# A change to a kernel

A Trainium2 kernel in Tile. Each change is traced through the code before it is run; then its result is given, and at the end why.

## The kernel

This version passes the check below. Parts that the changes do not touch are left out, as marked.

~~~python
from contextlib import ExitStack
from itertools import groupby
import concourse.bass as bass
import concourse.tile as tile
from concourse import mybir
from concourse._compat import with_exitstack
F32 = mybir.dt.float32
BF16 = mybir.dt.bfloat16
U8 = mybir.dt.uint8
U32 = mybir.dt.uint32
I32 = mybir.dt.int32
AF = mybir.ActivationFunctionType
ALU = mybir.AluOpType
AX = mybir.AxisListType
P = 128
B = 8
S = 128
D = 256
NC = D // P
T = B * S
# ... lines 21 to 27 left out
C_ID, C_LE, C_GT, C_CAUS, C_BO16, C_ONES = 0, 128, 256, 384, 512, 640
C_HM16, C_HM8, C_IOTA, C_COST, C_FREQ, C_NST = 768, 776, 792, 800, 808, 812
# ... lines 30 to 34 left out
def mm(nc, out, pairs):
    for i, (lhsT, rhs) in enumerate(pairs):
        nc.tensor.matmul(out, lhsT, rhs, start=(i == 0), stop=(i == len(pairs) - 1))
class Ctx:
    def __init__(self, nc, tc, a):
        self.nc, self.tc, self.a = nc, tc, a
        self.turn = 0
    def evac(self, out, in_):
        self.turn += 1
        if self.turn % 2:
            self.nc.scalar.copy(out, in_)
        else:
            self.nc.vector.tensor_copy(out, in_)
    def psum(self, shape, dtype, tag, bufs):
        if self.scores:
            tag, bufs = (tag, self.scores[tag]) if tag in self.scores else ("tr", self.scores["tr"])
        return self.ps.tile(list(shape), dtype, tag=tag, name=f"ps_{tag}", bufs=bufs)
    def mmt(self, shape=(P, 512), dtype=F32):
        return self.psum(shape, dtype, "mm", 4)
    def trt(self, shape=(P, 4, P), dtype=F32):
        return self.psum(shape, dtype, "tr", 2)
    def ot(self, shape=(P, D)):
        return self.psum(shape, F32, "o", 2)
    def pot(self):
        return self.psum((P, 4, P), F32, "po", 1)
    def banks(self, scores=None):
        self.bank.close()
        self.turn += 1
        self.scores = scores
        self.ps = self.bank.enter_context(
            self.tc.tile_pool(name=f"ps{self.turn}", bufs=2, space=bass.MemoryType.PSUM, reuse_waits="tile")
# ... lines 66 to 68 left out
    def weights(self, pack, rows=None):
        nc = self.nc
        w = self.wp.tile([P, W_COLS], F32, tag="w", name="w", bufs=2)
        if pack.shape[0] == P:
            nc.sync.dma_start(w[:, 0 : pack.shape[1]], pack)
        else:
            nc.sync.dma_start(w[:, 0 : pack.shape[0]], pack.partition_broadcast(P))
        if rows is not None:
            m = rows.shape[0]
            r = self.wp.tile([P, R_COLS], F32, tag="r", name="r", bufs=2)
            nc.sync.dma_start(r[:, 0:m], rows.partition_broadcast(P))
            return w, r
        return w
    def exp_table(self, keep=True):
        ins = self.nc.scalar.preload_act_table_set("natural_log_exp_and_others")
# ... lines 84 to 96 stand in the diff
        return w
    def norm(self, bias=None):
        nc, x = self.nc, self.x
        stats = self.sm.tile([P, B, 6], F32, name="ln_stats")
        mv = self.sm.tile([P, B, 2], F32, name="ln_mv")
        rstd = self.sm.tile([P, B], F32, name="ln_rstd")
        for b in range(B):
            nc.vector.bn_stats(stats[:, b, :], x[:, b, :])
            nc.vector.bn_aggr(mv[:, b, :], stats[:, b, :])
        var = self.sm.tile([P, B], F32, name="ln_var")
        nc.vector.tensor_scalar(var, mv[:, :, 1], 1e-05, None, ALU.add)
        self.exp_table()
        self.rsqrt(rstd, var)
        xn = self.xp.tile([P, B, D], F32, name="xn", bufs=1)
        xnT = self.xp.tile([P, NC, T], F32, name="xnT", bufs=1)
        for b in range(B):
            nc.vector.tensor_scalar(
                xn[:, b, :], x[:, b, :], mv[:, b, 0:1], rstd[:, b : b + 1], ALU.subtract, ALU.mult
            )
            if bias is not None:
                nc.gpsimd.tensor_tensor(x[:, b, :], x[:, b, :], bias, ALU.add)
        for g in range(2):
            for c in range(NC):
                pt = self.trt()
                for j in range(4):
                    nc.tensor.transpose(pt[:, j, :], xn[:, 4 * g + j, c * P : (c + 1) * P], self.ident)
                self.evac(xnT[:, c, g * 512 : (g + 1) * 512], pt.rearrange("p j t -> p (j t)"))
        return xn, xnT
    def add_x(self, b, y):
        self.nc.vector.tensor_tensor(self.x[:, b, :], y, self.x[:, b, :], ALU.add)
def tok(b):
    return slice(b * S, (b + 1) * S)
def scores(k, psc, q, kb):
    for r in range(4):
        rows = slice(32 * r, 32 * r + 32)
        rhs = kb[rows]
        n = rhs.shape[1] * rhs.shape[2]
        k.nc.tensor.matmul(psc(r, n), q[rows], rhs, start=True, stop=True)
# ... lines 135 to 138 left out
        pt = k.trt()
# ... lines 140 to 142 left out
def l0_attn(k):
# ... lines 144 to 148 left out
    _, xnT = k.norm(bp)
    H, HD = 16, 16
    with k.tc.tile_pool(name="l0a", bufs=2) as wk_:
        qT = wk_.tile([P, NC, T], F32, name="qT", bufs=1)
        kb = wk_.tile([P, NC, 2, T], F32, name="kb", bufs=1)
# ... lines 154 to 160 left out
        for g in range(2):
            ts_ = slice(g * 512, (g + 1) * 512)
            for o in range(NC):
                pm = k.mmt()
                mm(nc, pm, [(wq[:, c, o * P : (o + 1) * P], xnT[:, c, ts_]) for c in range(NC)])
                nc.scalar.activation(qT[:, o, ts_], pm, AF.Identity, bias=bq[:, o : o + 1])
                pm = k.mmt()
                mm(nc, pm, [(wk[:, c, o * P : (o + 1) * P], xnT[:, c, ts_]) for c in range(NC)])
                nc.scalar.activation(
                    kb[:, o, 0, ts_], pm, AF.Identity, bias=bkm[:, o, 0:1], scale=k.m16[:, 0:1]
# ... lines 171 to 174 left out
        for b in range(B):
            pv = k.ot()
            mm(nc, pv, [(xnT[:, c, tok(b)], wv[:, c, :]) for c in range(NC)])
            for o in range(NC):
                cs = slice(o * P, (o + 1) * P)
                nc.vector.tensor_tensor(
                    va[:, b, 2 * o : 2 * o + 2, :, 0:HD].rearrange("p j r d -> p r j d"),
                    pv[:, cs].rearrange("p (r j d) -> p r j d", r=4, d=HD),
                    bv[:, cs].rearrange("p (r j d) -> p r j d", r=4, d=HD),
                    ALU.add,
                )
        caus = k.c[:, C_CAUS : C_CAUS + P].unsqueeze(1).to_broadcast([P, H, P])
        k.banks({"tr": 2, "po": 1, "o": 1})
# ... lines 188 to 193 stand in the diff
            s = S_[b] = wk_.tile([P, 4, 4, P], F32, name="s", bufs=4)
            sv = s.rearrange("p r g t -> p (r g) t")
            nc.vector.tensor_tensor(sv, psc.rearrange("p r (g t) -> p (r g) t", t=P), caus, ALU.add)
        def less_max(b):
            sv = S_[b].rearrange("p r g t -> p (r g) t")
            mx = k.sm.tile([P, H], F32, name="mx")
            nc.vector.tensor_reduce(mx, sv, AX.X, ALU.max)
            nc.gpsimd.tensor_tensor(sv, sv, mx.unsqueeze(2).to_broadcast([P, H, P]), ALU.subtract)
        def values(b):
            po = PO[b] = k.pot()
            def use(g, pT):
# ... lines 205 to 209 left out
        def exp(b):
            sf = S_[b].rearrange("p r g t -> p (r g t)")
            nc.scalar.activation(sf, sf, AF.Exp, scale=HD**-0.5)
        def copied(b):
            OS[b] = back(k, wk_, PO[b])
        def turn(b):
            PB[b] = back_turned(k, OS[b])
        def divided(b):
            pb = PB[b].rearrange("p g (r e) -> p g r e", e=32)
            rec = k.sm.tile([P, 4, 4], F32, name="rec")
            nc.vector.reciprocal(rec, pb[:, :, :, HD])
# ... lines 221 to 229 left out
        def project(b):
            ov = OB[b].rearrange("p o r j d -> p (o r j d)").rearrange("p (t s) -> p s t", s=2)
            py = PY[b] = k.ot()
            mm(nc, py, [(ov[:, s_, :], wp[:, s_, :]) for s_ in range(2)])
        in_step(
            k, B,
            (3, copied), (3, turn), (0, score), (3, divided), (0, less_max),
# ... lines 237 to 249 left out
def all_turned(k, wk_, src, copies):
    out = []
    for g in range(4):
        pt = k.trt()
        for r in range(4):
            k.nc.tensor.transpose(pt[:, r, :], src(g)[:, r, :], k.ident)
        out.append(wk_.tile([P, 4, P], F32, name="pT", bufs=5))
# ... lines 257 to 267 left out
def in_step(k, n, *stages):
    with k.tc.manual_schedule():
        for t in range(n + max(lag for lag, _ in stages)):
            for lag, f in stages:
                if 0 <= t - lag < n:
                    f(t - lag)
def l0_xattn(k):
# ... lines 275 to 279 left out
    _, xnT = k.norm(r[:, 0:256])
    H, HD = 32, 8
    with k.tc.tile_pool(name="l0x", bufs=2) as wk_, ExitStack() as inner:
        pr = inner.enter_context(k.tc.tile_pool(name="l0xp", bufs=2))
# ... lines 284 to 301 left out
        qT = wk_.tile([P, NC, T], F32, name="qT", bufs=1)
# ... lines 303 to 357 left out
        wk_ = inner.enter_context(k.tc.tile_pool(name="l0xa", bufs=2, reuse_waits="tile"))
        k.banks({"tr": 3, "po": 1})
        SC, PT = {}, {}
        S_, PO, OS, PB, OB, OT, PY = {}, {}, {}, {}, {}, {}, {}
# ... lines 362 to 374 left out
        def score(u):
# ... lines 376 to 388 left out
        def turn_p(u):
# ... lines 390 to 405 left out
        def last(f):
            return lambda u: f(u // NC) if u % NC else None
        def copied(b):
            OS[b] = back(k, wk_, PO[b])
        def turn(b):
            PB[b] = back_turned(k, OS[b])
# ... lines 412 to 439 left out
def l0_ffn(k):
# ... lines 441 to 444 left out
    with k.tc.tile_pool(name="l0f", bufs=2) as wk_:
# ... lines 446 to 461 left out
        wg, wv = (wb[:, m, :].rearrange("p (c n) -> p c n", c=NC) for m in range(2))
        wo = wb[:, 2, :].rearrange("p (c n) -> p c n", c=8)
        for _ in range(4):
            next(pieces)
        x = k.x
        stats = k.sm.tile([P, B, 6], F32, name="ln_stats")
        mv = k.sm.tile([P, B, 2], F32, name="ln_mv")
        rstd = k.sm.tile([P, B], F32, name="ln_rstd")
# ... lines 470 to 474 left out
        xn = k.xp.tile([P, B, D], F32, name="xn", bufs=1)
# ... lines 476 to 484 left out
        nc.vector.tensor_reduce(gx, xn, AX.X, ALU.max, apply_absolute_value=True)
# ... lines 486 to 502 left out
        for b in range(B):
# ... lines 504 to 533 left out
            py = k.ot()
            mm(nc, py, [(hT[:, c, :], wo[:, c, :]) for c in range(8)])
            nc.vector.scalar_tensor_tensor(x[:, b, :], py, gh, x[:, b, :], ALU.mult, ALU.add)
def l1_attn(k):
# ... lines 538 to 541 left out
    H, HD = 16, 16
    with k.tc.tile_pool(name="l1a", bufs=2) as wk_:
# ... lines 544 to 551 left out
        _, xnT = k.norm()
        G = 4
        for b0 in range(0, B, G):
# ... lines 555 to 590 left out
            for i in range(G):
                zT = wk_.tile([P, NC, P], F32, name="zT")
                turned(k, z[:, i, :], lambda g0, m: zT, NC)
                py = k.ot()
                mm(nc, py, [(zT[:, c, :], wof[:, c, :]) for c in range(NC)])
                k.add_x(b0 + i, py)
def folds(k, pool):
# ... lines 598 to 613 left out
    for name, to, wv_at, wo_at, kv in (("p4", k.wvo1, 1536, 2048, KV_ALL), ("p10", k.wvo3, 1280, 1536, KV_HALF)):
        n = max(kv) + 1
        for hg in range(4):
# ... lines 617 to 621 left out
            for g in range(2):
# ... lines 623 to 626 left out
                at = 4 * hg + 2 * g
# ... lines 628 to 641 left out
class Heads:
    def __init__(self, k, wk_, wvo):
        self.k, self.wk, self.wvo = k, wk_, wvo
        self.p, self.pT, self.uT, self.po = {}, {}, {}, {}
    def bank(self, tag, shape=(P, 4, P), bufs=1):
        return self.k.ps.tile(list(shape), F32, tag=tag, name="ps_" + tag, bufs=bufs)
    def sbuf(self, name, bufs=1):
        return self.wk.tile([P, 4, P], F32, name=name, bufs=bufs)
    def turn_p(self, u):
        k = self.k
        pt = self.bank("tr", bufs=2)
        p = self.p.pop(u)
        for j in range(4):
            k.nc.tensor.transpose(pt[:, j, :], p[:, j, :], k.ident)
        self.pT[u] = self.sbuf("pT")
        k.nc.scalar.copy(self.pT[u], pt)
    def mix(self, u):
        k = self.k
        pu = self.bank("u")
        mm(k.nc, pu, [(k.cx[:, u // 4, :], self.pT.pop(u))])
        self.uT[u] = self.sbuf("uT", 2)
        k.nc.scalar.copy(self.uT[u], pu)
    def output(self, u):
        k = self.k
        b, hg = divmod(u, 4)
        if hg == 0:
            self.po[b] = self.bank("o", (P, D), 2)
        uT = self.uT.pop(u)
# ... lines 670 to 673 left out
        if hg == 3:
            k.add_x(b, self.po.pop(b))
def l1_xattn(k):
    nc, a = k.nc, k.a
    HD = 128
# ... lines 679 to 681 left out
    nc.vector.tensor_tensor(gqk, g2[:, 0:1], g2[:, 1:2], ALU.mult)
    with (
        k.tc.tile_pool(name="l1x", bufs=2, reuse_waits="tile") as wk_,
        k.tc.tile_pool(name="l1xw", bufs=1, reuse_waits="tile") as wp,
    ):
        wvo = wp.tile([P, 16, D], F32, name="wvo")
        wkk = wp.tile([P, 4, 512], F32, name="wkk")
        wq = wp.tile([P, 4, NC, 512], F32, name="wq")
        for hg in range(4):
            nc.sync.dma_start(wq[:, hg].rearrange("p c n -> p (c n)"), a["p4"][hg][:, 0:1024])
        for hg in range(4):
# ... lines 693 to 698 stand in the diff
        Q, K, R, QN, KN, QT, KT, SC = ({} for _ in range(8))
        def queries(u):
            b, hg = divmod(u, 4)
            Q[u] = h.bank("q")
            mm(nc, Q[u], [(xnT[:, c, tok(b)], wq[:, hg, c, :]) for c in range(NC)])
        def keys(u):
            b, hg = divmod(u, 4)
            K[u] = h.bank("k")
            mm(nc, K[u], [(k.ctxT[:, b, :], wkk[:, hg, :])])
        def squares(u, of, n):
            if n == 0:
                R[u] = k.sm.tile([P, 2, 4], F32, name="rqk", bufs=3)
            sq = h.sbuf("sq", 2)
            nc.scalar.activation(sq, of[u], AF.Square)
            nc.vector.tensor_reduce(R[u][:, n, :], sq, AX.X, ALU.add)
        def norms(u):
            x = R.pop(u).rearrange("p n j -> p (n j)")
            nc.vector.tensor_scalar(x, x, 1.0 / HD, 1e-05, ALU.mult, ALU.add)
            r = k.sm.tile([P, 2, 4], F32, name="rqk1")
            k.rsqrt(r.rearrange("p n j -> p (n j)"), x)
            for n, (src, dst, name) in enumerate(((Q, QN, "qn"), (K, KN, "kn"))):
                dst[u] = h.sbuf(name)
                nc.vector.tensor_tensor(
                    dst[u], src.pop(u), r[:, n, :].unsqueeze(2).to_broadcast([P, 4, P]), ALU.mult
                )
        def turn(u, src, dst, name):
            pt = h.bank("tr", bufs=2)
            t = src.pop(u)
            for j in range(4):
                nc.tensor.transpose(pt[:, j, :], t[:, j, :], k.ident)
            dst[u] = h.sbuf(name)
            if src is QN:
                nc.scalar.copy(dst[u], pt)
            else:
                nc.scalar.activation(dst[u], pt, AF.Copy, scale=gqk)
        def score(u):
            SC[u] = h.bank("sc")
            for j in range(4):
                mm(nc, SC[u][:, j, :], [(QT[u][:, j, :], KT[u][:, j, :])])
            del QT[u], KT[u]
        def soften(u):
            psc = SC.pop(u)
            mx = k.sm.tile([P, 4], F32, name="mx")
            nc.vector.tensor_reduce(mx, psc, AX.X, ALU.max)
            s = h.p[u] = h.sbuf("s", 3)
            nc.vector.tensor_tensor(s, psc, mx.unsqueeze(2).to_broadcast([P, 4, P]), ALU.subtract)
            nc.scalar.activation(s, s, AF.Exp, scale=HD**-0.5)
            sums = k.sm.tile([P, 4], F32, name="sums")
# ... lines 747 to 757 stand in the diff
    top = k.sm.tile([P, B, 8], F32, name="top")
    idx = k.sm.tile([P, B, 8], U32, name="idx")
    idf = k.sm.tile([P, B, 8], F32, name="idf")
    for b in range(B):
        nc.vector.max(top[:, b, :], probs[:, b, :])
        nc.vector.max_index(idx[:, b, :], top[:, b, :], probs[:, b, :])
    nc.vector.tensor_copy(idf, idx)
    iota = k.c[:, C_IOTA : C_IOTA + 8].unsqueeze(1).to_broadcast([P, B, 8])
    hots = []
    for n in range(2):
        hot = k.sm.tile([P, B, 8], F32, name=f"hot{n}")
        nc.vector.tensor_tensor(hot, iota, idf[:, :, n].unsqueeze(2).to_broadcast([P, B, 8]), ALU.is_equal)
        hots.append(hot)
    return top, hots
def softmax_small(k, lg, probs):
    nc = k.nc
    n = lg.shape[2]
    mx = k.sm.tile([P, B], F32, name="gmx")
    nc.vector.tensor_reduce(mx, lg, AX.X, ALU.max)
    nc.vector.tensor_tensor(lg, lg, mx.unsqueeze(2).to_broadcast([P, B, n]), ALU.subtract)
    nc.scalar.activation(lg, lg, AF.Exp)
    nc.vector.tensor_reduce(mx, lg, AX.X, ALU.add)
    nc.vector.reciprocal(mx, mx)
    nc.vector.tensor_tensor(probs, lg, mx.unsqueeze(2).to_broadcast([P, B, n]), ALU.mult)
# ... lines 782 to 787 stand in the diff
        w = k.moe.tile([P, MOE_COLS], F32, name=f"moe{n}", bufs=1)
        for e in range(EXPERTS):
# ... lines 790 to 863 stand in the diff
    w1, w3 = k.moe_w or moe_weights(k)
    with k.tc.tile_pool(name="l1f", bufs=2, reuse_waits="tile") as wk_:
# ... lines 866 to 906 stand in the diff
        def up(i):
            at = WH[i] = nc.tensor.value_load(whose[0:1, i : i + 1], min_val=0, max_val=(E - 1) * 1024)
            xT = XT.pop(i)
            p1 = bank("h1", (P, I), 2)
            mm(nc, p1, [(xT[:, c, :], w1[:, bass.ds(at + c * I, I)]) for c in range(NC)])
            sl = wk_.tile([P, I], F32, name="sl")
            nc.scalar.activation(sl, p1, AF.Silu)
            p3 = bank("h3", (P, I), 2)
            mm(nc, p3, [(xT[:, c, :], w3[:, bass.ds(at + c * I, I)]) for c in range(NC)])
            H[i] = wk_.tile([P, 4, P], F32, name="h")
            nc.vector.tensor_tensor(H[i].rearrange("p c t -> p (c t)"), p3, sl, ALU.mult)
        def turn(i):
            pt = bank("t", (P, 4, P))
            h = H.pop(i)
            for c in range(4):
                nc.tensor.transpose(pt[:, c, :], h[:, c, :], k.ident)
            HT[i] = wk_.tile([P, 4, P], F32, name="hT")
            nc.scalar.copy(HT[i], pt)
        def down(i):
            at = WH.pop(i)
# ... lines 927 to 948 stand in the diff
    wqkv = w[:, 0:1536].rearrange("p (c n) -> p c n", c=NC)
    wo = w[:, 1536:2048].rearrange("p (c n) -> p c n", c=NC)
    dp = w[:, 2048:2050]
    _, xnT = k.norm()
    with k.tc.tile_pool(name="l2a", bufs=2) as wk_:
        dec = k.sm.tile([P, 2], F32, name="dec")
        nc.scalar.activation(dec, dp, AF.Exp, scale=-1.0)
        nc.vector.tensor_scalar(dec, dec, 1.0, None, ALU.add)
        nc.vector.reciprocal(dec, dec)
        dt_ = wk_.tile([P, NC, B, S], F32, name="dect", bufs=1)
        nst = k.c[:, C_NST : C_NST + S].unsqueeze(1).to_broadcast([P, B, S])
        for o in range(NC):
            nc.vector.tensor_scalar(dt_[:, o, :, :], nst, dec[:, o : o + 1], None, ALU.mult)
        qT = wk_.tile([P, NC, T], F32, name="qT", bufs=1)
        kT = wk_.tile([P, NC, T], F32, name="kT", bufs=1)
        kvT = wk_.tile([P, NC, T], F32, name="kvT", bufs=1)
        for o in range(NC):
            for g in range(2):
                ts_ = slice(g * 512, (g + 1) * 512)
                for n, dst in ((0, qT), (1, kT), (2, kvT)):
                    pm = k.mmt()
                    cs = slice(n * D + o * P, n * D + (o + 1) * P)
                    mm(nc, pm, [(wqkv[:, c, cs], xnT[:, c, ts_]) for c in range(NC)])
                    if n < 2:
                        t = wk_.tile([P, 512], F32, name="t")
                        nc.vector.tensor_scalar(t, pm, 0.0, None, ALU.min)
                        nc.scalar.activation(t, t, AF.Exp)
                        nc.vector.scalar_tensor_tensor(dst[:, o, ts_], pm, 0.0, t, ALU.max, ALU.add)
                    else:
                        nc.vector.tensor_tensor(dst[:, o, ts_], pm, kT[:, o, ts_], ALU.mult)
            rkv = wk_.tile([P, T], F32, name="rkv")
            rks = wk_.tile([P, T], F32, name="rks")
            dd = dt_[:, o, :, :].rearrange("p b s -> p (b s)")
            nc.vector.tensor_tensor_scan(rkv, dd, kvT[:, o, :], 0.0, ALU.mult, ALU.add)
            nc.vector.tensor_tensor_scan(rks, dd, kT[:, o, :], 0.0, ALU.mult, ALU.add)
            nc.gpsimd.tensor_tensor(rks, rks, qT[:, o, :], ALU.mult)
            nc.gpsimd.tensor_tensor(rkv, rkv, qT[:, o, :], ALU.mult)
            for g in range(2):
                ts_ = slice(g * 512, (g + 1) * 512)
                pd = k.mmt()
# ... lines 989 to 993 left out
        for b in range(B):
            py = k.ot()
            mm(nc, py, [(qT[:, c, tok(b)], wo[:, c, :]) for c in range(NC)])
            k.add_x(b, py)
def l2_xattn(k):
# ... lines 999 to 1006 left out
    _, xnT = k.norm(bo)
    H, HD, G = 16, 16, 4
    with k.tc.tile_pool(name="l2x", bufs=2) as wk_, ExitStack() as inner:
        pr = inner.enter_context(k.tc.tile_pool(name="l2xp", bufs=2))
# ... lines 1011 to 1031 left out
        qT = wk_.tile([P, NC, T], F32, name="qT", bufs=1)
# ... lines 1033 to 1073 left out
        wk_ = inner.enter_context(k.tc.tile_pool(name="l2xa", bufs=2, reuse_waits="tile"))
        parts = ((0, SM), (SM, S))
        k.banks({"tr": 2, "po": 2})
        SC, PT = {}, {}
        S_, PO, OS, OB, OT, PY = {}, {}, {}, {}, {}, {}
        act, dve = nc.scalar.copy, nc.vector.tensor_copy
        def score(b):
# ... lines 1081 to 1097 left out
        def turn_p(b):
# ... lines 1099 to 1143 left out
def l2_ffn(k):
    nc, a = k.nc, k.a
    E, R = 6, 16
# ... lines 1147 to 1154 left out
    _, xnT = k.norm(bb)
    pl = k.ot((P, B, E))
    for b in range(B):
        mm(nc, pl[:, b, :], [(xnT[:, c, tok(b)], wr[:, c, :]) for c in range(NC)])
    lg = k.sm.tile([P, B, E], F32, name="lg6")
    nc.vector.tensor_tensor(lg, pl, br.unsqueeze(1).to_broadcast([P, B, E]), ALU.add)
    probs = k.sm.tile([P, B, 8], F32, name="probs")
    nc.vector.memset(probs, -1.0)
    softmax_small(k, lg, probs[:, :, 0:E])
    _, hots = top2(k, probs)
# ... lines 1165 to 1168 left out
    with k.tc.tile_pool(name="l2f", bufs=2) as wk_:
        for b in range(B):
# ... lines 1171 to 1183 left out
            py = k.ot()
            mm(nc, py, [(xnT[:, c, tok(b)], wb[:, c, :]) for c in range(NC)] + [(hT, wB)])
            k.add_x(b, py)
def l3_attn(k):
    nc, a = k.nc, k.a
    H, HD, DI = 64, 64, 4096
    parts = k.tc.dram_tile([3, H, B, S], BF16, name="parts")
    K = 3 + 3 * 2 * B
    with (
        k.tc.tile_pool(name="l3a", bufs=1, reuse_waits="tile") as wk_,
        k.tc.tile_pool(name="l3aw", bufs=1, reuse_waits="tile") as wp,
    ):
        def tile_(shape, name, bufs=1, pool=wk_):
            return pool.tile([P, *shape], F32, name=name, bufs=bufs)
        XZ, WO = {}, {}
        def load(p):
            XZ[p] = tile_([2, NC, 2 * P], "wxz", 3, wp)
            WO[p] = tile_([2, D], "wo", 4, wp)
            st = a["p9s"][p // 2]
            at = p % 2 * 2 * P
# ... lines 1204 to 1220 left out
        _, xnT = k.norm()
        le = k.c[:, C_LE : C_LE + P]
# ... lines 1223 to 1235 left out
        def bank(tag, bufs=2):
            return k.ps.tile([P, 512], F32, tag=tag, name="ps_" + tag, bufs=bufs)
# ... lines 1238 to 1259 left out
        def sums(n):
# ... lines 1261 to 1264 left out
        def decay(n, i):
# ... lines 1266 to 1271 left out
            at = 2 * n + h
# ... lines 1273 to 1275 left out
        def exp(n, h):
            at = 2 * n + h
# ... lines 1278 to 1293 left out
        PY = {}
        def scan(n):
            dtx, ee = DTX.pop(n), EE.pop(n)
            for g in range(2):
                py = PY[n, g] = bank("ty")
# ... lines 1299 to 1305 left out
            YG[n] = tile_([T], "yg", 4)
# ... lines 1307 to 1312 left out
        def gate(n, g):
# ... lines 1314 to 1317 left out
            at = slice(n % 2 * P, n % 2 * P + P)
# ... lines 1319 to 1335 left out
        def output(some, b):
# ... lines 1337 to 1341 left out
        with k.tc.manual_schedule():
            ze, ul = (tile_([2, B, H], "yg", 4) for _ in range(2))
# ... lines 1344 to 1374 left out
            rest = ul.rearrange("p i b h -> p (i b h)")[:, 0:512].rearrange("p (i s) -> p i s", s=S)
# ... lines 1376 to 1486 left out
            pr = bank("ty")
# ... lines 1488 to 1498 left out
def l3_xattn(k):
    nc = k.nc
    HD = 128
    wk_ = k.l3x
# ... lines 1503 to 1507 left out
    _, xnT = k.norm()
    k.banks()
    h = Heads(k, wk_, wvo)
    TT, SC, SUM = {}, {}, {}
    def queries(u):
# ... lines 1513 to 1518 left out
    def score(u):
# ... lines 1520 to 1529 left out
    def soften(u):
        s = h.p[u]
        nc.scalar.activation(s, s, AF.Exp, scale=HD**-0.5)
        sums = k.sm.tile([P, 4], F32, name="sums")
# ... lines 1534 to 1541 left out
def l3_ffn(k):
# ... lines 1543 to 1545 left out
    up = w[:, 256:512]
    sw1, sw2 = w[:, 512:640], w[:, 640:768]
    core = w[:, 768:1280].rearrange("p (c n) -> p c n", c=NC)
# ... lines 1549 to 1557 left out
    _, xnT = k.norm()
# ... lines 1559 to 1561 left out
    pl = k.ot((P, B, 8))
# ... lines 1563 to 1566 left out
    lg = k.sm.tile([P, B, 8], F32, name="lg")
    nc.vector.tensor_tensor(lg, pl, lb.unsqueeze(1).to_broadcast([P, B, 8]), ALU.add)
    probs = k.sm.tile([P, B, 8], F32, name="probs")
    softmax_small(k, lg, probs)
    top, hots = top2(k, probs)
# ... lines 1572 to 1583 left out
    rest = k.sm.tile([P, B, 8], F32, name="rest")
# ... lines 1585 to 1587 left out
    with k.tc.tile_pool(name="l3f", bufs=2) as wk_:
# ... lines 1589 to 1599 left out
        zero = wk_.tile([8, P], F32, name="zero", bufs=1)
# ... lines 1601 to 1630 left out
        for e, hid in enumerate(HID):
            n = hid // P
            for h in range(2):
# ... lines 1634 to 1639 left out
                for i in range(4):
                    b = 4 * h + i
                    py = k.ot((P, P))
# ... lines 1643 to 1647 left out
        for b in range(B):
            pt = k.trt((P, P))
            nc.tensor.transpose(pt, acc[:, b, :], k.ident)
            oT = wk_.tile([P, P], F32, name="oT")
            k.evac(oT, pt)
            py = k.ot()
            mm(nc, py, [(gx[:, c, tok(b)], core[:, c, :]) for c in range(NC)] + [(oT, up)])
            k.add_x(b, py)
LAYERS = [
    l0_attn, l0_xattn, l0_ffn,
# ... lines 1658 to 1662 left out
def decoder(ctx: ExitStack, tc: tile.TileContext, a, out):
    nc = tc.nc
    k = Ctx(nc, tc, a)
    const = ctx.enter_context(tc.tile_pool(name="const", bufs=1))
    k.xp = ctx.enter_context(tc.tile_pool(name="xp", bufs=1))
    k.sm = ctx.enter_context(tc.tile_pool(name="sm", bufs=2))
    k.c = const.tile([P, C_N], F32, name="consts")
    nc.sync.dma_start(k.c, a["consts"])
    k.x = const.tile([P, B, D], F32, name="x")
    for g in range(2):
        nc.scalar.dma_start(k.x[:, 4 * g : 4 * g + 4, :], a["x"][4 * g : 4 * g + 4].rearrange("b s d -> s b d"))
    k.ident = k.c[:, C_ID : C_ID + P]
    k.ones = k.c[:, C_ONES : C_ONES + P]
    k.ident_b = const.tile([P, P], BF16, name="ident_b")
    nc.vector.tensor_copy(k.ident_b, k.ident)
    small = const.tile([P, 3], F32, name="small")
    for i, value in enumerate((1e-05, 1e-06, 1.5707963267948966)):
        nc.gpsimd.memset(small[:, i : i + 1], value)
    k.eps5, k.eps6, k.half_pi = (small[:, i : i + 1] for i in range(3))
    masks = const.tile([P, 6], F32, name="masks")
    k.m16, k.m8 = masks[:, 0:2], masks[:, 2:6]
    for m, at in ((k.m16, C_HM16), (k.m8, C_HM8)):
        n = m.shape[1]
        nc.vector.tensor_reduce(m, k.c[:, at : at + 4 * n].rearrange("p (r j) -> p j r", j=n), AX.X, ALU.add)
    k.bank = ctx.enter_context(ExitStack())
    k.banks()
    k.ctxT = const.tile([P, B, S], F32, name="ctxT")
# ... lines 1690 to 1699 stand in the diff
    with tc.tile_pool(name="start", bufs=1) as start:
        rows = start.tile([2 * B, 2 * B, S], BF16, name="less_own_rows")
        nc.gpsimd.tensor_scalar(
# ... lines 1703 to 1711 stand in the diff
    k.wqk3 = tc.dram_tile([P, NC, 16, P], F32, name="wqk3")
    with tc.tile_pool(name="mask", bufs=1) as start:
        mu = start.tile([P, B, S], U8, name="mu")
        nc.gpsimd.dma_start(
            mu.rearrange("p b s -> p (b s)"), a["mask_BxS2_bf1"].rearrange("b s -> (b s)").partition_broadcast(P)
        )
        nc.vector.tensor_copy(k.mb, mu)
        nc.vector.tensor_reduce(k.anyk, k.mb, AX.X, ALU.max)
        nc.vector.tensor_scalar(k.mb, k.mb, 1.0, -NEG, ALU.subtract, ALU.mult)
    if l0_ffn not in LAYERS:
        with tc.tile_pool(name="folds", bufs=2) as pool:
            for _ in folds(k, pool):
                pass
    homes = {l1_xattn: "moe", l1_ffn: "moe", l3_attn: None, l3_xattn: "wp2", l3_ffn: "wp2"}
    homes.update({f: "wp1" for f in (l2_attn, l2_xattn, l2_ffn)})
    for home, some in groupby(LAYERS, lambda f: homes.get(f, "wp0")):
        with ExitStack() as pools:
            if home == "wp2":
                k.l3x = pools.enter_context(tc.tile_pool(name="l3x", bufs=2, reuse_waits="tile"))
            if home:
                bufs = 1 if home == "moe" else 2
                pool = pools.enter_context(tc.tile_pool(name=home, bufs=bufs, reuse_waits="tile"))
                if home == "moe":
                    k.moe, k.moe_w = pool, None
# ... lines 1736 to 1742 left out
def _arrays(i):
    import numpy as np
    f32 = np.float32
    def rows(m):
        n = m.shape[0] // P
        return m.reshape(n, P, -1).transpose(1, 0, 2).reshape(P, -1)
    def pack(*parts):
        return np.ascontiguousarray(np.concatenate(parts, 1))
    def below(m):
        return np.concatenate([m, np.zeros((P - m.shape[0], m.shape[1]), m.dtype)])
    def cols(v):
        return v.reshape(-1, P).T
    a = {n: i[n] for n in ("x", "ctx_1024", "fside_BxSx2_0")}
    a["mask_BxS2_bf1"] = np.ascontiguousarray(i["mask_BxS2_bf1"]).view(np.uint8)
    at = np.arange(P)
# ... lines 1758 to 1867 left out
    ex = range(8)
# ... lines 1869 to 1892 left out
~~~

## The check

Each version is built for the chip and then run in the instruction-level simulator with its race detector on. The run must end, and the outputs must be finite and agree with the reference within bounds. A version can fail by a data race, a semaphore race, a deadlock, NaN or inf, wrong values, a read of memory that it has not written, or a refusal by the build. The simulator fills memory that was never written with NaN and refuses most reads of bytes that still belong to an earlier tile. Tile gives a tile its slot at its first write; tiles of one tag take their slots in the order in which the code first writes them, while other ready work may be reordered; a deadlock over slots is found when the kernel is built. The race detector takes semaphore waits and drains, with what follows from them, as order. Queue order serves between TensorE's matmuls and transposes, except in the row-tile case below; on another engine it does not order a compute instruction's write after an earlier compute instruction's read, whatever the distance. It also counts as data races, when nothing orders them, two engines on one PSUM bank and 32-partition quadrant, reads included; two matmuls from different row tiles of one tiling mode into one bank and quadrant; and two Pool instructions in which different Q7 cores both read or both write the same 16 partitions, the cores being counted from each operand's start partition. A wait on an engine's compute instruction covers its earlier compute instructions. Most reads of SBUF or PSUM bytes last written under another tensor's name are refused, padding included.

## Change 1, to the kernel above

~~~diff
--- before.py
+++ after.py
@@ -84,13 +84,17 @@
         if keep:
             self.tc.keep_in_program_order(ins)
     def rsqrt(self, out, x):
+        self.rsqrt_begun(out, x)()
+    def rsqrt_begun(self, out, x):
         nc = self.nc
         t = self.sm.tile(list(x.shape), F32, name="rs_t", bufs=4)
         nc.scalar.activation(t, x, AF.Ln)
         nc.scalar.activation(out, t, AF.Exp, scale=-0.5)
-        nc.vector.tensor_tensor(t, out, out, ALU.mult)
-        nc.vector.scalar_tensor_tensor(t, t, -0.5, x, ALU.mult, ALU.mult)
-        nc.vector.scalar_tensor_tensor(out, t, 1.5, out, ALU.add, ALU.mult)
+        def rest():
+            nc.vector.tensor_tensor(t, out, out, ALU.mult)
+            nc.vector.scalar_tensor_tensor(t, t, -0.5, x, ALU.mult, ALU.mult)
+            nc.vector.scalar_tensor_tensor(out, t, 1.5, out, ALU.add, ALU.mult)
+        return rest
     def stream(self, pack):
         w = self.wp.tile([P, ST_COLS], F32, tag="st", name="st", bufs=2)
         self.nc.sync.dma_start(w[:, 0 : pack.shape[1]], pack)
@@ -188,6 +192,8 @@
         S_, PO, OS, PB, OB, PY = {}, {}, {}, {}, {}, {}
         act = nc.scalar.copy
         def score(b):
+            if b == 2:
+                clear_rows(k)
             psc = k.sct()
             for o in range(NC):
                 scores(k, lambda r, n: psc[:, r, o * 256 : o * 256 + n], qT[:, o, tok(b)], kb[:, o, :, tok(b)])
@@ -693,6 +699,7 @@
             nc.sync.dma_start(wkk[:, hg, :], a["p4"][hg][:, 1024:1536])
         nc.sync.dma_start(wvo, k.wvo1)
         k.moe_w = moe_weights(k)
+        k.route = route = Route(k, lambda: h.bank("o", (P, 512), 2))
         _, xnT = k.norm()
         k.banks()
         h = Heads(k, wk_, wvo)
@@ -747,11 +754,16 @@
             nc.vector.tensor_reduce(sums, s, AX.X, ALU.add)
             nc.vector.reciprocal(sums, sums)
             nc.gpsimd.tensor_tensor(s, s, sums.unsqueeze(2).to_broadcast([P, 4, P]), ALU.mult)
+        def last(f):
+            return lambda u: f(u // 4) if u % 4 == 3 else None
         in_step(
             k, 4 * B,
-            (0, queries), (2, soften), (0, lambda u: squares(u, Q, 0)), (3, h.turn_p), (0, keys),
-            (0, lambda u: squares(u, K, 1)), (1, lambda u: turn(u, QN, QT, "qT")), (0, norms),
-            (1, lambda u: turn(u, KN, KT, "kT")), (3, h.mix), (4, h.output), (1, score),
+            (5, last(route.stats)), (6, last(route.logits)), (8, last(route.rank)),
+            (0, queries), (2, soften), (0, lambda u: squares(u, Q, 0)), (8, last(route.send)),
+            (3, h.turn_p), (0, keys), (6, last(route.caps)),
+            (0, lambda u: squares(u, K, 1)), (1, lambda u: turn(u, QN, QT, "qT")), (5, last(route.rows)), (0, norms),
+            (1, lambda u: turn(u, KN, KT, "kT")), (7, last(route.choose)), (3, h.mix), (5, last(route.turn)),
+            (4, h.output), (1, score),
         )
 def top2(k, probs):
     nc = k.nc
@@ -782,6 +794,12 @@
 EXPERTS, CHOICES = 8, 2
 BLOCKS = (CHOICES * T + EXPERTS * (P - 1)) // P
 MOE_COLS = EXPERTS * 1024
+ROW = D + 2
+def clear_rows(k):
+    n = k.rows_in.shape[0] // P
+    k.nc.gpsimd.dma_start(
+        k.rows_in.rearrange("(n p) d -> p n d", p=P), k.zero_rows.unsqueeze(1).to_broadcast([P, n, ROW])
+    )
 def moe_weights(k):
     ws = []
     for n in range(2):
@@ -790,74 +808,157 @@
             k.nc.sync.dma_start(w[:, e * 1024 : (e + 1) * 1024], k.a["p5"][e][:, n * 1024 : (n + 1) * 1024])
         ws.append(w)
     return ws
-def places(k, pool, hots):
-    nc = k.nc
-    E = EXPERTS
-    def small(name, shape, dtype=F32):
-        return pool.tile([P, *shape], dtype, name=name, bufs=1)
-    m = small("m_to", (B, E))
-    nc.vector.tensor_tensor(m, hots[0], hots[1], ALU.add)
-    before = small("m_before", (B + 1, E))
-    nc.vector.memset(before[:, 0, :], 0.0)
-    for b in range(B):
-        nc.vector.tensor_tensor(before[:, b + 1, :], before[:, b, :], m[:, b, :], ALU.add)
-    pr = k.ot((P, B * E + E))
-    mm(
-        nc, pr[:, 0 : B * E],
-        [
-            (k.c[:, C_LE : C_LE + P], m.rearrange("p b e -> p (b e)")),
-            (k.ones, before[:, 0:B, :].rearrange("p b e -> p (b e)")),
-        ],
-    )
-    mm(nc, pr[:, B * E :], [(k.ones, before[:, B, :])])
-    iota = k.c[:, C_IOTA : C_IOTA + 8]
-    full = small("m_full", (8,))
-    nc.vector.tensor_scalar(full, iota, float(P), None, ALU.mult)
-    more = small("m_more", (E, 8))
-    nc.vector.tensor_tensor(
-        more,
-        pr[:, B * E :].unsqueeze(2).to_broadcast([P, E, 8]),
-        full.unsqueeze(1).to_broadcast([P, E, 8]),
-        ALU.is_gt,
-    )
-    n = small("m_n", (E,))
-    nc.vector.tensor_reduce(n, more, AX.X, ALU.add)
-    ends = small("m_ends", (E,))
-    ones = k.ones[:, 0:E]
-    nc.vector.tensor_tensor_scan(ends, ones, n, 0.0, ALU.mult, ALU.add)
-    first = small("m_first", (E,))
-    nc.vector.tensor_tensor(first, ends, n, ALU.subtract)
-    nc.vector.tensor_scalar(first, first, float(P), -1.0, ALU.mult, ALU.add)
-    at = small("m_at", (B, E))
-    nc.vector.tensor_tensor(
-        at,
-        pr[:, 0 : B * E].rearrange("p (b e) -> p b e", e=E),
-        first.unsqueeze(1).to_broadcast([P, B, E]),
-        ALU.add,
-    )
-    place = small("m_place", (CHOICES, B))
-    for c in range(CHOICES):
-        t = small(f"m_t{c}", (B, E))
-        nc.vector.tensor_tensor(t, at, hots[c], ALU.mult)
-        nc.vector.tensor_reduce(place[:, c, :], t, AX.X, ALU.add)
-    idx = small("m_idx", (CHOICES, B), U32)
-    nc.vector.tensor_copy(idx, place)
-    count = small("m_count", (BLOCKS,))
-    nc.vector.tensor_tensor_scan(
-        count, k.ones[:, 0:BLOCKS], k.ones[:, 0:BLOCKS], -1.0, ALU.mult, ALU.add
-    )
-    past = small("m_past", (BLOCKS, E))
-    nc.vector.tensor_tensor(
-        past,
-        count.unsqueeze(2).to_broadcast([P, BLOCKS, E]),
-        ends.unsqueeze(1).to_broadcast([P, BLOCKS, E]),
-        ALU.is_ge,
-    )
-    nc.vector.tensor_reduce(count, past, AX.X, ALU.add)
-    nc.vector.tensor_scalar(count, count, float(E - 1), 1024.0, ALU.min, ALU.mult)
-    whose = small("m_whose", (BLOCKS,), I32)
-    nc.vector.tensor_copy(whose, count)
-    return idx, whose
+class Route:
+    def __init__(self, k, bank):
+        nc, E = k.nc, EXPERTS
+        self.k, self.bank = k, bank
+        self.sent = []
+        self.wg = self.tile("wgate", [NC, E])
+        nc.sync.dma_start(self.wg, k.a["p5g"].rearrange("p (c n) -> p c n", c=NC))
+        self.le, self.all = (self.tile(n, [P], BF16) for n in ("le_b", "ones_b"))
+        nc.gpsimd.tensor_copy(self.le, k.c[:, C_LE : C_LE + P])
+        nc.gpsimd.tensor_copy(self.all, k.ones)
+        self.before = self.tile("before", [B + 1, E], BF16)
+        nc.gpsimd.memset(self.before[:, 0, :], 0.0)
+        at = self.tile("at", [2])
+        nc.vector.tensor_reduce(at[:, 0:1], k.c[:, C_GT : C_GT + P], AX.X, ALU.add)
+        nc.vector.tensor_scalar(at[:, 0:1], at[:, 0:1], 2.0, 1.0, ALU.mult, ALU.add)
+        nc.vector.tensor_scalar(at[:, 1:2], at[:, 0:1], 1.0, None, ALU.add)
+        self.at = at
+        self.first = self.tile("e_first", [8])
+        nc.vector.tensor_scalar(self.first, k.c[:, C_IOTA : C_IOTA + 8], float(T), -1.0, ALU.mult, ALU.add)
+        self.v = {}
+    def tile(self, name, shape, dtype=F32, bufs=1):
+        return self.k.moe.tile([P, *shape], dtype, name="rt_" + name, bufs=bufs)
+    def stats(self, b):
+        k, nc = self.k, self.k.nc
+        st, mv, var = self.tile("st", [6]), self.tile("mv", [2], bufs=2), self.tile("var", [1], bufs=2)
+        nc.vector.bn_stats(st, k.x[:, b, :])
+        nc.vector.bn_aggr(mv, st)
+        nc.vector.tensor_scalar(var, mv[:, 1:2], 1e-05, None, ALU.add)
+        rstd = self.tile("rstd", [1], bufs=2)
+        self.v[b] = mv, rstd, k.rsqrt_begun(rstd, var)
+    def rows(self, b):
+        mv, rstd, rest = self.v[b]
+        rest()
+        k, nc = self.k, self.k.nc
+        xr = self.tile("xr", [CHOICES, ROW], bufs=2)
+        nc.vector.tensor_scalar(xr[:, 0, 0:D], k.x[:, b, :], mv[:, 0:1], rstd, ALU.subtract, ALU.mult)
+        self.v[b] = xr
+    def turn(self, b):
+        k, nc, xr = self.k, self.k.nc, self.v[b]
+        nc.gpsimd.tensor_copy(xr[:, 1, 0:D], xr[:, 0, 0:D])
+        bank = self.bank()
+        pt = bank[:, 0:D].rearrange("p (c t) -> p c t", c=NC)
+        for c in range(NC):
+            nc.tensor.transpose(pt[:, c, :], xr[:, 0, c * P : (c + 1) * P], k.ident)
+        xT = self.tile("xT", [NC, P])
+        nc.scalar.copy(xT, pt)
+        self.v[b] = xr, xT, bank
+    def logits(self, b):
+        k, nc = self.k, self.k.nc
+        xr, xT, bank = self.v[b]
+        pl = bank[:, D : D + 8]
+        mm(nc, pl, [(xT[:, c, :], self.wg[:, c, :]) for c in range(NC)])
+        ex = self.tile("ex", [8])
+        nc.scalar.activation(ex, pl, AF.Exp, scale=1.0 / 15.0)
+        self.v[b] = xr, bank, pl, ex
+    def caps(self, b):
+        nc = self.k.nc
+        xr, bank, pl, cap = self.v[b]
+        top = self.tile("top", [8])
+        nc.vector.tensor_scalar(cap, cap, 1.0, None, ALU.add)
+        nc.vector.reciprocal(cap, cap)
+        nc.vector.tensor_scalar(cap, cap, -60.0, 30.0, ALU.mult, ALU.add)
+        nc.vector.max(top, cap)
+        nc.vector.tensor_scalar(cap, cap, top[:, 0:1], None, ALU.subtract)
+        sums = self.tile("sums", [1])
+        nc.scalar.activation(cap, cap, AF.Exp, accum_out=sums)
+        self.v[b] = xr, bank, cap, sums
+    def choose(self, b):
+        k, nc = self.k, self.k.nc
+        xr, bank, e, sums = self.v[b]
+        nc.vector.reciprocal(sums, sums)
+        nc.vector.tensor_scalar(e, e, sums, None, ALU.mult)
+        top, idx, idf = self.tile("top", [8]), self.tile("idx", [8], U32), self.tile("idf", [8])
+        nc.vector.max(top, e)
+        nc.vector.max_index(idx, top, e)
+        nc.vector.tensor_copy(idf, idx)
+        iota = k.c[:, C_IOTA : C_IOTA + 8]
+        hots = self.tile("hots", [CHOICES, 8])
+        for c in range(CHOICES):
+            nc.vector.tensor_scalar(hots[:, c, :], iota, idf[:, c : c + 1], None, ALU.is_equal)
+        m = self.tile("m", [8], BF16)
+        nc.vector.tensor_tensor(m, hots[:, 0, :], hots[:, 1, :], ALU.add)
+        nc.vector.tensor_tensor(self.before[:, b + 1, :], self.before[:, b, :], m, ALU.add)
+        nc.vector.tensor_copy(xr[:, :, D], top[:, 0:CHOICES])
+        self.v[b] = xr, bank, hots, m
+    def rank(self, b):
+        nc = self.k.nc
+        xr, bank, hots, m = self.v[b]
+        pr = bank[:, D + 8 : D + 16]
+        mm(nc, pr, [(self.le, m), (self.all, self.before[:, b, :])])
+        if b == B - 1:
+            self.total = bank[:, D + 16 : D + 24]
+            mm(nc, self.total, [(self.all, self.before[:, B, :])])
+        at, place, idx = self.tile("place_of", [8]), self.tile("place", [CHOICES]), self.tile("to", [CHOICES], U32, 2)
+        t = self.tile("t", [CHOICES, 8])
+        nc.vector.tensor_tensor(at, pr, self.first, ALU.add)
+        nc.vector.tensor_tensor(t, hots, at.unsqueeze(1).to_broadcast([P, CHOICES, 8]), ALU.mult)
+        nc.vector.tensor_reduce(place, t, AX.X, ALU.add)
+        nc.vector.tensor_copy(idx, place)
+        self.v[b] = xr, idx
+    def send(self, b):
+        k = self.k
+        xr, idx = self.v.pop(b)
+        for c in range(CHOICES):
+            k.nc.gpsimd.tensor_scalar(xr[:, c, D + 1 :], self.at[:, c : c + 1], float(2 * b * S), None, ALU.add)
+            ins = k.nc.gpsimd.indirect_dma_start(
+                out=k.rows_in,
+                out_offset=bass.IndirectOffsetOnAxis(ap=idx[:, c : c + 1], axis=0),
+                in_=xr[:, c, :],
+                in_offset=None,
+            )
+            for other in self.sent:
+                k.tc.declare_no_dep(ins.ins, other.ins, reason="rows go to different places")
+            self.sent.append(ins)
+    def blocks(self):
+        k, nc, E = self.k, self.k.nc, EXPERTS
+        iota = k.c[:, C_IOTA : C_IOTA + 8]
+        full = self.tile("full", [8])
+        nc.vector.tensor_scalar(full, iota, float(P), None, ALU.mult)
+        n_of = self.tile("n_of", [E])
+        nc.vector.tensor_copy(n_of, self.total)
+        more = self.tile("more", [E, 8])
+        nc.vector.tensor_tensor(
+            more, n_of.unsqueeze(2).to_broadcast([P, E, 8]), full.unsqueeze(1).to_broadcast([P, E, 8]), ALU.is_gt
+        )
+        n = self.tile("n", [E])
+        nc.vector.tensor_reduce(n, more, AX.X, ALU.add)
+        ends = self.tile("ends", [E])
+        nc.vector.tensor_tensor_scan(ends, k.ones[:, 0:E], n, 0.0, ALU.mult, ALU.add)
+        number = self.tile("number", [BLOCKS])
+        nc.vector.tensor_tensor_scan(
+            number, k.ones[:, 0:BLOCKS], k.ones[:, 0:BLOCKS], -1.0, ALU.mult, ALU.add
+        )
+        past = self.tile("past", [BLOCKS, E])
+        of_blocks = ends.unsqueeze(1).to_broadcast([P, BLOCKS, E])
+        nc.vector.tensor_tensor(past, number.unsqueeze(2).to_broadcast([P, BLOCKS, E]), of_blocks, ALU.is_ge)
+        count, start = self.tile("count", [BLOCKS]), self.tile("begin", [BLOCKS])
+        nc.vector.tensor_reduce(count, past, AX.X, ALU.add)
+        nc.vector.tensor_tensor(past, past, of_blocks, ALU.mult)
+        nc.vector.tensor_reduce(start, past, AX.X, ALU.max)
+        nc.vector.tensor_tensor(start, number, start, ALU.subtract)
+        nc.vector.scalar_tensor_tensor(start, count, float(T // P), start, ALU.mult, ALU.add)
+        nc.vector.tensor_scalar(start, start, float(E * T // P), float(P), ALU.min, ALU.mult)
+        p = self.tile("p", [1])
+        nc.vector.tensor_reduce(p, k.c[:, C_GT : C_GT + P], AX.X, ALU.add)
+        nc.vector.tensor_scalar(start, start, p, None, ALU.add)
+        take, whose = self.tile("take", [BLOCKS], U32), self.tile("whose", [BLOCKS], I32)
+        nc.vector.tensor_copy(take, start)
+        nc.vector.tensor_scalar(count, count, float(E - 1), 1024.0, ALU.min, ALU.mult)
+        nc.vector.tensor_copy(whose, count)
+        return take, whose
 def l1_ffn(k):
     nc, a = k.nc, k.a
     E, I = EXPERTS, 512
@@ -866,41 +967,29 @@
         w2 = wk_.tile([P, MOE_COLS], F32, name="moe2", bufs=1)
         for e in range(E):
             nc.sync.dma_start(w2[:, e * 1024 : (e + 1) * 1024], a["p5"][e][:, 2048:3072])
-        wg = k.sm.tile([P, NC, 8], F32, name="wgate")
-        nc.sync.dma_start(wg, a["p5g"].rearrange("p (c n) -> p c n", c=NC))
-        xn, xnT = k.norm()
-        pl = k.ot((P, B, 8))
-        for b in range(B):
-            mm(nc, pl[:, b, :], [(xnT[:, c, tok(b)], wg[:, c, :]) for c in range(NC)])
-        lg = k.sm.tile([P, B, 8], F32, name="lg")
-        nc.scalar.activation(lg, pl, AF.Tanh, scale=1.0 / 30.0)
-        nc.vector.tensor_scalar(lg, lg, 30.0, None, ALU.mult)
-        probs = k.sm.tile([P, B, 8], F32, name="probs")
-        softmax_small(k, lg, probs)
-        top, hots = top2(k, probs)
-        idx, whose = places(k, wk_, hots)
-        sent = []
-        for c in range(CHOICES):
+        if k.route is None:
+            k.route = r = Route(k, lambda: k.mmt())
+            k.exp_table()
             for b in range(B):
-                ins = nc.gpsimd.indirect_dma_start(
-                    out=k.rows_in,
-                    out_offset=bass.IndirectOffsetOnAxis(ap=idx[:, c, b : b + 1], axis=0),
-                    in_=xn[:, b, :],
-                    in_offset=None,
-                )
-                for other in sent:
-                    k.tc.declare_no_dep(ins.ins, other.ins, reason="rows go to different places")
-                sent.append(ins)
+                for stage in (r.stats, r.rows, r.turn, r.logits, r.caps, r.choose, r.rank, r.send):
+                    stage(b)
+        take, whose = k.route.blocks()
         k.banks()
-        XT, H, HT = {}, {}, {}
+        XS, XT, H, HT = ({} for _ in range(4))
         def bank(tag, shape, bufs=1):
             return k.ps.tile(list(shape), F32, tag=tag, name="ps_" + tag, bufs=bufs)
         def fetch(i):
-            xs = wk_.tile([P, D], F32, name="xs", bufs=4)
-            nc.sync.dma_start(xs, k.rows_in[i * P : (i + 1) * P, :])
+            xs = XS[i] = wk_.tile([P, ROW], F32, name="xs", bufs=6)
+            nc.gpsimd.indirect_dma_start(
+                out=xs,
+                out_offset=None,
+                in_=k.rows_in,
+                in_offset=bass.IndirectOffsetOnAxis(ap=take[:, i : i + 1], axis=0),
+            )
+        def turn_x(i):
             pt = bank("x", (P, NC, P))
             for c in range(NC):
-                nc.tensor.transpose(pt[:, c, :], xs[:, c * P : (c + 1) * P], k.ident)
+                nc.tensor.transpose(pt[:, c, :], XS[i][:, c * P : (c + 1) * P], k.ident)
             XT[i] = wk_.tile([P, NC, P], F32, name="xT")
             nc.vector.tensor_copy(XT[i], pt)
         WH = {}
@@ -927,22 +1016,25 @@
             hT = HT.pop(i)
             py = bank("y", (P, D))
             mm(nc, py, [(hT[:, c, :], w2[:, bass.ds(at + c * D, D)]) for c in range(4)])
-            y = wk_.tile([P, D], F32, name="y")
-            nc.vector.tensor_copy(y, py)
-            nc.sync.dma_start(k.rows_out[i * P : (i + 1) * P, :], y)
-        in_step(k, BLOCKS, (2, turn), (1, up), (0, fetch), (2, down))
+            xs = XS.pop(i)
+            to = wk_.tile([P, 1], U32, name="to")
+            nc.gpsimd.tensor_copy(to, xs[:, D + 1 : D + 2])
+            y = wk_.tile([P, D], F32, name="y", bufs=3)
+            nc.vector.tensor_scalar(y, py, xs[:, D : D + 1], None, ALU.mult)
+            nc.gpsimd.indirect_dma_start(
+                out=k.rows_out,
+                out_offset=bass.IndirectOffsetOnAxis(ap=to[:, 0:1], axis=0),
+                in_=y,
+                in_offset=None,
+            )
+        in_step(k, BLOCKS, (3, turn), (2, up), (0, fetch), (1, turn_x), (3, down))
         for b in range(B):
+            y2 = wk_.tile([P, CHOICES, D], F32, name="y2", bufs=8)
+            (nc.sync, nc.scalar)[b % 2].dma_start(
+                y2, k.rows_out[1 + CHOICES * b * S : 1 + CHOICES * (b + 1) * S, :].rearrange("(p c) d -> p c d", c=CHOICES)
+            )
             for c in range(CHOICES):
-                yg = wk_.tile([P, D], F32, name="yg", bufs=8)
-                nc.gpsimd.indirect_dma_start(
-                    out=yg,
-                    out_offset=None,
-                    in_=k.rows_out,
-                    in_offset=bass.IndirectOffsetOnAxis(ap=idx[:, c, b : b + 1], axis=0),
-                )
-                nc.vector.scalar_tensor_tensor(
-                    k.x[:, b, :], yg, top[:, b, c : c + 1], k.x[:, b, :], ALU.mult, ALU.add
-                )
+                k.add_x(b, y2[:, c, :])
 def l2_attn(k):
     nc, a = k.nc, k.a
     w = k.weights(a["p6"])
@@ -1690,10 +1782,13 @@
     k.cx = const.tile([P, B, P], F32, name="cx")
     nc.scalar.dma_start(k.cx, a["ctx_1024"].rearrange("b s d -> s b d"))
     turned(k, k.cx.rearrange("p b d -> p (b d)"), lambda g, m: k.ctxT[:, g : g + m, :], B)
-    k.rows_in = tc.dram_tile([BLOCKS * P, D], F32, name="rows_in")
-    k.rows_out = tc.dram_tile([BLOCKS * P, D], F32, name="rows_out")
-    zero = const.tile([P, D], F32, name="zero_rows")
-    nc.gpsimd.memset(zero, 0.0)
+    k.rows_in = tc.dram_tile([EXPERTS * T + P, ROW], F32, name="rows_in")
+    k.rows_out = tc.dram_tile([1 + CHOICES * T, D], F32, name="rows_out")
+    k.zero_rows = const.tile([P, ROW], F32, name="zero_rows")
+    nc.gpsimd.memset(k.zero_rows, 0.0)
+    k.route = None
+    if l0_attn not in LAYERS:
+        clear_rows(k)
     k.zero_b = const.tile([P, P], BF16, name="zero_b")
     nc.gpsimd.memset(k.zero_b, 0.0)
     k.less_own = tc.dram_tile([2 * B, 2 * B, S], BF16, name="less_own")
@@ -1703,9 +1798,6 @@
             rows, k.c[0 : 2 * B, C_ID : C_ID + 2 * B].unsqueeze(2).to_broadcast([2 * B, 2 * B, S]), -1.0, None, ALU.mult
         )
         nc.gpsimd.dma_start(k.less_own, rows)
-    nc.gpsimd.dma_start(
-        k.rows_in.rearrange("(n p) d -> p n d", p=P), zero.unsqueeze(1).to_broadcast([P, BLOCKS, D])
-    )
     k.mb = const.tile([P, B, S], F32, name="mb")
     k.anyk = const.tile([P, B], F32, name="anyk")
     k.wvo1, k.wvo3 = (tc.dram_tile([P, 16, D], F32, name=n) for n in ("wvo1", "wvo3"))
~~~

### Trace

1. Hunks in order.
- `rsqrt` splits into two ScalarE ops and a deferred VectorE `rest`; tag `rs_t`, bufs 4.
- `l0_attn.score` calls `clear_rows` at b == 2; DRAM `rows_in`.
- `l1_xattn` builds `Route` on PSUM tag "o", shape (P, 512), bufs 2, shared with `Heads.output`.
- `in_step` gains route stages at lags 5 to 8.
- `ROW = 258`; `clear_rows` is new.
- `places` becomes `Route`; `rt_*` tiles in pool `moe`; scatter into `rows_in`.
- `l1_ffn`: gather by `take`, new `turn_x`, `xs` bufs 6.
- `down` scatters `y` into `rows_out` by `to`; plain loads `y2`.
- `decoder`: `rows_in` [8320, 258], `rows_out` [2049, 256], `zero_rows`; the old clear is removed.

2. Stage timing. With u = 4b+3: stats, rows and turn run at t = 4b+8, logits and caps at 4b+9, choose at 4b+10, rank and send at 4b+11. `h.output(4b+3)` with `add_x` runs at 4b+7, so stats reads the finished x. The list order inside a tick is stats, rows, turn; logits, caps; rank, send, which matches the `self.v` tuples. For b = 7 the last tick is 39, inside `range(40)`.

3. Do two slots of tag "o" suffice? `po[b]` is first written at t = 4b+4 and last read at 4b+7. The route bank R_b is first written at 4b+8 in turn, which is listed before output, and last read in rank at 4b+11. The write order is po0, R0, po1, R1, po2.
- R0 and po1 (t=8): po0 was freed at 7, so both fit.
- R1 (t=12) needs R0, freed at 11; po2 needs po1, freed at 11.
- R7 (t=36) follows R6 and po7, both done at 35.

R7 lives until `blocks` reads `self.total`. Banks: q, k, tr×2, u, o×2, sc make 8. The tile grows from 1 KiB to one full bank, so the count is unchanged.

4. Groups in one bank. The transposes write columns 0:256, `pl` 256:264, `pr` 264:272, `total` 272:280. The Trainium skill, PSUM page, says a first matmul clears the written-bits of the bank and keeps the data. The two matmuls of `pr` finish in program order before `total` starts, so no open group loses its bits. ScalarE reads `pt` and `pl` while TensorE writes other columns of the same tile. Tile serialises same-bank pairs of two engines within one tensor, which closes this.

5. `rs_t` slots. At t = 4b+8 stats allocates one, rows runs `rest` later in the tick, and norms then allocates another. At most two are live against four. `mv`, `var` and `rstd` are consumed in the same tick.

6. `xr` (bufs 2) is written at 4b+8 and sent at 4b+11. Columns 0:256 come from rows (c=0) and turn (c=1), column 256 from choose, column 257 from send. All 258 columns are written before each scatter. The tag `rt_top` is allocated in caps and again in choose; the first is last read in caps, so one slot serves. The GpSimd operands are all in SBUF and start at partition 0. `xr[:, 1, 0:D]` is copied from a VectorE write on the same partitions.

7. Gate value. 30·tanh(l/30) = 30 − 60/(exp(l/15)+1). The code forms exp(pl/15), adds 1, takes the reciprocal, then applies ×(−60)+30, which agrees. An overflow needs l above about 1300, which normalised rows do not suggest. The result differs from the tanh table by rounding. Top-2 could flip only for a near tie, a small risk of wrong values. `accum_out=sums` gives the softmax denominator; its exact semantics are not printed.

8. bf16 counts. `m` holds 0 or 1, and `before` is at most 8 per partition, both exact. `pr` accumulates in fp32 to at most 1024. Both matmul operands are bf16. The add into `before` has a bf16 output; it is a plain `tensor_tensor`, and no printed line shows a builder check on it.

9. Scatter rows. `first` = e·1024 − 1 and the inclusive rank runs from 1 to 1024, so rows lie in e·1024 to e·1024+1023. They are unique per expert, and the two choices name different experts. That makes `declare_no_dep` true among the sends. The clear at l0 is ordered before them by the tracked write on `rows_in`. It has 65 rows per partition, 8320 runs of 1032 bytes, from the GpSimd queue. The old clear had 23 × 128 runs; whether 8320 meets a descriptor limit is not shown.

10. The row index p. `at` and `p` sum `k.c[:, C_GT : C_GT + P]` along the free axis. The lines that build this constant are left out. The `le` matmul needs le[k, m] = 1 for k ≤ m, so a gt of the same orientation has gt[p, j] = 1 for p > j, which sums to p. The opposite orientation gives 127 − p. That permutation is harmless in `take`, but it would misplace `at` and give wrong values. The constant's name supports p.

11. Blocks. BLOCKS = (2048 + 8·127)//128 = 23. Take n = [2,2,3,2,2,2,3,2], so ends = 2,4,7,9,11,13,16,18.
- i=0: count 0, start 0, rows 0 to 127.
- i=5: count 2, max end 4, start 2·8+1 = 17, rows from 2176, the second block of expert 2.
- i=22: count 8, start 64+4, clamped to 64, rows 8192 to 8319, inside 8320 and zeroed.

`whose` clamps to 7·1024, inside `max_val`.

12. Return rows. A real row carries 1 + 2bS + 2p + c, at most 1 + 1792 + 254 + 1 = 2048. The `y2` load reads rows 1+256b onward as "(p c) d", which matches, and every row from 1 to 2048 is written once. A padding row carries weight 0 and index 0, so y = 0 goes to row 0, which is never read. Does the repeat fail? The Trainium skill, DMA Bandwidth & Descriptors page, warns that repeated scatter indices in one DMA leave one writer's data. All the writers hold zeros. The 23 scatters carry no `declare_no_dep`, so Tile orders them against each other. The remaining exposure is overlapping writes inside one DMA, and the listed race rules do not settle that case.

13. `l1_ffn` slots. `xs(i)` is written at t=i and last read in down at i+3, so four are live against six. `XT(i)` is written at i+1 and read at i+2, where up is listed before turn_x. `H` is written at i+2 and read at i+3. PSUM: x, h1×2, h3×2, t, y make 7 banks. `WH` now spans one tick, as before. `y` reads one PSUM tensor with an SBUF pointer scalar, which is legal.

14. SBUF. The `moe` pool gains about 2 KiB for each of two `xr`, 1 KiB for `xT`, and small tiles. In `l1f`, `y2` takes 16 KiB against 8, and `xs` 6 KiB against 4. With 96 KiB of expert weights this sits well under 208 KiB; the full total depends on lines left out.

15. Weighing. No fault follows with certainty from the printed lines. The possible faults, ranked by when they are met: a build refusal (bf16 add, large clear), a race report on row 0 of `rows_out`, then wrong values from the gt orientation. The riskiest new access is the `rows_out` scatter. It is closed by `1 + CHOICES * b * S` in the `y2` load, which skips row 0, and by Tile's ordering of the scatters. The forecast is a pass.

Verdict before the run: it passes the check (chance of passing: 62 in 100).

### Result

The version passed the check. It also gave the right result on a Trainium2 chip.

## Why change 1 passed

A near version failed with a data race:

~~~text
RaceCondition: Single-core race (core 0)
WRITE(rows_out_99) without proper synchronization with prior op WRITE(rows_out_99) that updates DMASW1_49 to 80, but this WRITE only waited on DMASW1_49 >= 64. Both are SDMA packets (numbered per (queue, engine) ring, over the whole run, in the order their producers registered them): prior is packets on SWDGE queue 0 (qPoolDynamic) engines 8,9,10,11,12,13,14,15 (#33 on engine 0); current is packet #35 on SWDGE queue 0 (qPoolDynamic) engine 15: one is a single packet on engine 15 and the other is sprayed over several engines, of which that one is not known to move, alone, the bytes both touch,  [cut]
[cut]
~~~

From that version to this one (the hunks that bear on the fault; 3 others are left out):

~~~diff
--- before.py
+++ after.py
@@ -972,5 +976,5 @@
         take, whose = k.route.blocks()
         k.banks()
-        XS, XT, H, HT, sent = {}, {}, {}, {}, []
+        XS, XT, H, HT = ({} for _ in range(4))
         def bank(tag, shape, bufs=1):
             return k.ps.tile(list(shape), F32, tag=tag, name="ps_" + tag, bufs=bufs)
@@ -1018,5 +1022,5 @@
             y = wk_.tile([P, D], F32, name="y", bufs=3)
             nc.vector.tensor_scalar(y, py, xs[:, D : D + 1], None, ALU.mult)
-            ins = nc.gpsimd.indirect_dma_start(
+            nc.gpsimd.indirect_dma_start(
                 out=k.rows_out,
                 out_offset=bass.IndirectOffsetOnAxis(ap=to[:, 0:1], axis=0),
@@ -1024,7 +1028,4 @@
                 in_offset=None,
             )
-            for other in sent:
-                k.tc.declare_no_dep(ins.ins, other.ins, reason="places differ, but for the first, which none reads")
-            sent.append(ins)
         in_step(k, BLOCKS, (3, turn), (2, up), (0, fetch), (1, turn_x), (3, down))
         for b in range(B):
~~~

The riskiest place is the scatter in `down` into `k.rows_out`. The 23 blocks hold 2944 rows and 2048 are real, so 896 padding rows come from zeroed rows of `rows_in`, with index 0 and weight 0. A block holds 128 rows, so at least 7 scatters write row 0.

This version issues them as a bare `nc.gpsimd.indirect_dma_start(`, so Tile keeps the write-after-write waits on `rows_out`. The near version removed those waits with `declare_no_dep(..., reason="places differ, but for the first, which none reads")`. Its message shows one write to `rows_out_99` that waited for `DMASW1_49 >= 64`, while the prior write raises that semaphore to 80: one DMA's 16 short. The pair is likely two `down` scatters meeting on row 0.

The rule comes from the Trainium skill, "DMA: Bandwidth & Descriptors": sharing a queue does not order two DMAs, and the completion semaphore does. The message agrees.

The same call stands in `send` and is safe there, because `first` plus the rank gives every token and choice its own row of `rows_in`. The same page asks for unique indices within one scatter; row 0 breaks that, but it receives zeros and the `y2` loads start at row 1. The near version on a chip: not run.

The trace in hindsight. Step 12 decided it: it found the padding rows on row 0 and noted that the scatters "carry no `declare_no_dep`", the lines in which the near version differs.

Step 10 rested on left-out lines and guessed the orientation of `C_GT` from its name. Step 14 could not form the SBUF total. Steps 7, 8 and 9 left builder behaviour open.

The result settles these: the orientation is right, the space fits, `accum_out=sums` gives the denominator, the bf16 add into `before` builds, and the 8320-row clear completes. The check did not report the repeated index 0 inside one scatter, and the chip run was right.

To carry over. When an indirect scatter sends padding rows to one shared dummy row, check whether `declare_no_dep` is placed between those scatters. It is safe only where the destination rows differ across all the DMAs or something else still orders those that share a row, and a row that nobody reads still counts as a shared write.
